# A change to a kernel

A Trainium2 kernel in raw Bass. Each change is traced through the code before it is run; then its result is given, and at the end why.

## The inputs

The reference program's inputs, by name, type and shape:

~~~text
x: float32 [625, 768]
src: int32 [10000]
dst: int32 [10000]
L0_gnn_W1s: float32 [768, 768]
L0_gnn_b1s: float32 [768]
L0_gnn_W1d: float32 [768, 768]
L0_gnn_b1d: float32 [768]
L0_gnn_attn1: float32 [8, 96]
L0_gnn_ln1_w: float32 [768]
L0_gnn_ln1_b: float32 [768]
L0_gnn_Wos: float32 [768, 768]
L0_gnn_bos: float32 [768]
L0_gnn_Wod: float32 [768, 768]
L0_gnn_bod: float32 [768]
L0_gnn_attno: float32 [1, 768]
L0_gnn_lno_w: float32 [768]
L0_gnn_lno_b: float32 [768]
~~~

## The kernel

This version passes the check below. Parts that the changes do not touch are left out, as marked.

~~~python
from contextlib import ExitStack
import concourse.bass as bass
from concourse import mybir
ALU = mybir.AluOpType
ACT = mybir.ActivationFunctionType
AX_X = mybir.AxisListType.X
F32 = mybir.dt.float32
BF16 = mybir.dt.bfloat16
I32 = mybir.dt.int32
P = 128
NODES, EDGES, DIM, HEADS = 625, 10000, 768, 8
HD = DIM // HEADS
HALF = DIM // 2
KC = DIM // P
CHUNKS = -(-NODES // P)
LAST = NODES - (CHUNKS - 1) * P
TILES = 84
GROUPS = 6
GT = 16
TPAD = GROUPS * GT
ROW = DIM + HEADS
UN = 12
TURNS = TILES // UN
GB = 6
AB = 3
FB = 4
SPLIT = (400, 360)
EB = 2
DH = 2
QW = 256
DEN = CHUNKS * DIM
SLOTS = TPAD * P
STAGE = EDGES + SLOTS
PAD_DST = 1000.0
NO = -1.0e30
EPS = 1e-5
SLOPE = 0.2
SORT_SHIFT = 16384.0
ETILES = -(-EDGES // P)
RB = 1264
RBLOCKS = ETILES * P // RB
TINY = 1e-30
ACT_LAST = (1, 3)
SRC, DST = 0, 1
ORDER = ([(SRC, c) for c in range(CHUNKS)] + [(DST, c) for c in range(CHUNKS)],
         [(SRC, 0), (DST, 0), (SRC, 1), (DST, 1)] + [(SRC, c) for c in range(2, CHUNKS)]
         + [(DST, c) for c in range(2, CHUNKS)])
RSQRT_BITS = 1597463007.0
def gat_kernel(nc, x, src, dst, w1s, b1s, w1d, b1d, attn1, ln1w, ln1b,
               wos, bos, wod, bod, attno, lnow, lnob, out):
    staged = nc.dram_tensor("staged_edges", [2, STAGE], I32, kind="Internal").ap()
    runs = nc.dram_tensor("chunk_runs", [CHUNKS, 2, SLOTS], I32, kind="Internal").ap()
    rel_rows = nc.dram_tensor("relative_dst", [TPAD, P], BF16, kind="Internal").ap()
    tables = [nc.dram_tensor(f"fs_table{l}", [NODES, ROW], F32, kind="Internal").ap() for l in range(2)]
    with ExitStack() as ctx:
        def sb(name, shape, dt):
            return ctx.enter_context(nc.sbuf_tensor(name, shape, dt))
        def sem(name):
            return ctx.enter_context(nc.semaphore(name))
# ... lines 60 to 96 left out
        rows_f = sb("rows_f", [TPAD, 2, P], F32)
        rel_b = sb("rel_b", [TPAD, P], BF16)
        end_cols = sb("end_cols", [TPAD, 2, HEADS], F32)
        src_i = sb("src_i", [P, TPAD], I32)
# ... lines 101 to 125 left out
        ps = ctx.enter_context(nc.psum_tensor("ps", [P, 4096], F32))
        def part(at, *shape):
            n = 1
            for s in shape:
                n *= s
            v = arena[:, at:at + n]
            if len(shape) == 2:
                return v.rearrange("p (a b) -> p a b", a=shape[0])
            if len(shape) == 3:
                return v.rearrange("p (a b c) -> p a b c", a=shape[0], b=shape[1])
            return v
# ... lines 137 to 182 left out
        rank_iota = sem("rank_iota")
        ranked = sem("ranked")
        rank_tile = sem("rank_tile")
        rank_copy = sem("rank_copy")
        rank_out = sem("rank_out")
        edges_sorted = sem("edges_sorted")
        run_starts = sem("run_starts")
        tile_tables = sem("tile_tables")
        runs_made = sem("runs_made")
        rel_stored = sem("rel_stored")
        rows_in = sem("rows_in")
        dstbc_in = sem("dstbc_in")
        rows_conv = sem("rows_conv")
        rows_turned = sem("rows_turned")
        src_ready = sem("src_ready")
        dst_spread = sem("dst_spread")
        spread_copied = sem("spread_copied")
        ohT_ready = sem("ohT_ready")
        x_in = [sem(f"x_in{c}") for c in range(CHUNKS)]
        ws_in = [sem(f"ws_in{a}") for a in range(2)]
        wd_in = sem("wd_in")
        bias_in = sem("bias_in")
        norm_in = sem("norm_in")
        attn_in = sem("attn_in")
        turned = [sem(f"turned{b}") for b in range(2)]
        turn_copied = [sem(f"turn_copied{b}") for b in range(2)]
        proj_ready = [sem(f"proj_ready{b}") for b in range(2)]
        proj_free = [sem(f"proj_free{b}") for b in range(2)]
        row_ready = [sem(f"row_ready{b}") for b in range(2)]
        table_stored = sem("table_stored")
        fd_ready = sem("fd_ready")
        fd_part = sem("fd_part")
        gathered = [sem(f"gathered{u}") for u in range(GB)]
        g_free = [sem(f"g_free{u}") for u in range(GB)]
        idx_set = sem("idx_set")
        f_ready = [sem(f"f_ready{b}") for b in range(FB)]
        f_free = [sem(f"f_free{b}") for b in range(FB)]
        sum_ready = sem("sum_ready")
        heads_dve = sem("heads_dve")
        heads_act = sem("heads_act")
        logits_ready = sem("logits_ready")
        logits_turned = sem("logits_turned")
        tile_max = sem("tile_max")
        ends_turned = sem("ends_turned")
        chain_ready = sem("chain_ready")
        chain_spread = sem("chain_spread")
        shifted = sem("shifted")
        ends_split = sem("ends_split")
        exped = sem("exped")
        ex_turned = sem("ex_turned")
        ex_ready = sem("ex_ready")
        ex_split = sem("ex_split")
        zeros_set = sem("zeros_set")
        agg_in = [sem(f"agg_in{b}") for b in range(AB)]
        agg_free = [sem(f"agg_free{b}") for b in range(AB)]
        agg_done = sem("agg_done")
        normed = [sem(f"normed{c}") for c in range(CHUNKS)]
        v_exp = sem("v_exp")
        pos_ready = sem("pos_ready")
        elu_used = sem("elu_used")
        xb_ready = sem("xb_ready")
        relu_done = sem("relu_done")
        last_scale = sem("last_scale")
        relu_ready = sem("relu_ready")
        h_ready = sem("h_ready")
        out_ready = [sem(f"out_ready{c}") for c in range(CHUNKS)]
        out_stored = sem("out_stored")
        dve_step = sem("dve_step")
        TURN_PS = [(2048, 2560), (3072, 3584)]
        SPREAD_PS = [3584, 3072]
        SRC_PS, DST_PS, ENDS_PS, CNT_PS = 3072, 3072 + TPAD, 3072 + 2 * TPAD, 3984
        CHAIN_PS, CARRY_PS = 1024, 1536
        HG = GROUPS // 2
        HALVES = ((0, HG * GT // UN), (HG * GT // UN, TURNS))
        assert HG * GT % UN == 0
        def nth(i, u, n, more):
            return i * (UN // n) + (u // n + more)
        def landed(i, u, phase):
            return i * (16 * (UN // GB)) + 16 * (u // GB + 1 + TILES // GB * phase)
        block = ctx.enter_context(nc.Block())
        @block.sync
        def _(sp):
            sp.wait_ge(pads_set, 3)
            sp.dma_start(keys_i[0:125, 0:80], dst.rearrange("(p n) -> p n", p=125)).then_inc(keys_in, 16)
            with nc.allow_non_contiguous_dma("the first key of the next partition"):
                sp.dma_start(keys_i[0:124, 80:81], dst[80:EDGES].rearrange("(p n) -> p n", p=124)[:, 0:1]
                             ).then_inc(keys_in, 16)
            for a, v in enumerate((src, dst)):
                sp.dma_start(staged[a, 0:EDGES].rearrange("(b n) -> b n", b=16),
                             v.rearrange("(b n) -> b n", b=16)).then_inc(staged_in, 16)
                sp.dma_start(staged[a, EDGES:STAGE].rearrange("(p n) -> p n", p=P),
                             pads[:, a, :]).then_inc(staged_in, 16)
            sp.wait_ge(staged_in, 64)
            sp.wait_ge(edges_sorted, 1)
            sp.wait_ge(run_starts, 1)
            for c in range(CHUNKS):
                frm = sp.value_load(off_i[0:1, c:c + 1], min_val=0, max_val=EDGES) if c else 0
                sp.dma_start(runs[c, :, :].rearrange("a (b n) -> a b n", b=16),
                             staged[:, bass.ds(frm, SLOTS)].rearrange("a (b n) -> a b n", b=16)
                             ).then_inc(runs_made, 16)
            sp.wait_ge(rows_conv, 5)
            sp.dma_start(rel_rows[:, :], rel_b[:, :]).then_inc(rel_stored, 16)
            for l in range(2):
                for c in range(CHUNKS):
                    n = P if c < CHUNKS - 1 else LAST
                    sp.wait_ge(row_ready[0], 5 * l + c + 1)
                    sp.dma_start(tables[l][c * P:c * P + n, :], stage_f[0:n, 0, :]).then_inc(table_stored, 16)
                if l == 0:
                    sp.wait_ge(rel_stored, 16)
                    sp.dma_start(dst_bc, rel_rows[0:TILES, :].rearrange("t e -> (t e)").partition_broadcast(P)
                                 ).then_inc(dstbc_in, 16)
                    sp.wait_ge(fd_ready, CHUNKS)
                    for k in range(KC):
                        sp.wait_ge(heads_act, 6 * (k + 1))
                        sp.dma_start(w_s[:, k, :], wos[k * P:(k + 1) * P, :]).then_inc(ws_in[0], 16)
                        sp.dma_start(w_d[:, k, :], wod[k * P:(k + 1) * P, :]).then_inc(wd_in, 16)
                    sp.dma_start(ln_w[:, :], ln1w.partition_broadcast(P)).then_inc(norm_in, 16)
                    sp.dma_start(ln_b[:, :], ln1b.partition_broadcast(P)).then_inc(norm_in, 16)
                    sp.wait_ge(logits_ready, 1)
                    sp.dma_start(attn[:, :], attno.rearrange("h d -> (h d)").partition_broadcast(P)
                                 ).then_inc(attn_in, 16)
                    sp.dma_start(bias_s[:, :], bos.partition_broadcast(P)).then_inc(bias_in, 16)
                    sp.dma_start(bias_d[:, :], bod.partition_broadcast(P)).then_inc(bias_in, 16)
                else:
                    sp.wait_ge(h_ready, CHUNKS)
                    sp.dma_start(ln_w[:, :], lnow.partition_broadcast(P)).then_inc(norm_in, 16)
                    sp.dma_start(ln_b[:, :], lnob.partition_broadcast(P)).then_inc(norm_in, 16)
            for c in range(CHUNKS):
                n = P if c < CHUNKS - 1 else LAST
                sp.wait_ge(out_ready[c], 1)
                sp.dma_start(out[c * P:c * P + n, :], v_sb[0:n, c, :]).then_inc(out_stored, 16)
            sp.wait_ge(out_stored, 16 * CHUNKS)
        @block.gpsimd
        def _(pool):
            nc.gpsimd.memset(pads[:, 0, :], 0).then_inc(pads_set, 1)
            nc.gpsimd.memset(pads[:, 1, :], int(PAD_DST)).then_inc(pads_set, 1)
            nc.gpsimd.memset(keys_i[:, 80:81], int(PAD_DST)).then_inc(pads_set, 1)
            nc.gpsimd.memset(x_sb[:, CHUNKS - 1, :], 0.0).then_inc(pads_set, 1)
            for dstt, pattern, mult in ((iota_f[:, :], [[1, P]], 0), (iota_p[:, :], [[1, 1]], 1),
                                        (iota_t[:, :], [[1, TPAD]], 0), (iota_128k[:, :], [[P, 80]], 0)):
                nc.gpsimd.iota(dstt, pattern, base=0, channel_multiplier=mult,
                               allow_small_or_imprecise_dtypes=True).then_inc(consts_set, 1)
            nc.gpsimd.memset(ones[:, :], 1.0).then_inc(consts_set, 1)
            nc.gpsimd.memset(minus_one[:, :], -1.0).then_inc(consts_set, 1)
            nc.gpsimd.memset(zero_w[:, :], 0.0).then_inc(consts_set, 1)
            nc.gpsimd.memset(zero_m[:, :], 0.0).then_inc(consts_set, 1)
            nc.gpsimd.memset(relu_sum[:, :, :], 0.0).then_inc(consts_set, 1)
            nc.gpsimd.memset(lin[:, :, :], 0.0).then_inc(consts_set, 1)
            pool.wait_ge(flag_ready, 1)
            unsorted = pool.value_load(flag_i[0:1, 0:1], min_val=0, max_val=EDGES)
            with pool.If(unsorted > 0):
                pool.wait_ge(staged_in, 64)
                with nc.allow_non_contiguous_dma("edges to columns"):
                    for a in range(2):
                        pool.dma_start(rk_col_i[:, a, :], staged[a, 0:ETILES * P]
                                       .rearrange("(t p) -> p t", p=P)).then_inc(rank_cols, 16)
                nc.gpsimd.iota(rk_iota, [[1, RB]], base=0, channel_multiplier=0,
                               allow_small_or_imprecise_dtypes=True).then_inc(rank_iota, 1)
                nc.gpsimd.iota(rk_eno, [[P, ETILES]], base=0, channel_multiplier=1,
                               allow_small_or_imprecise_dtypes=True).then_inc(rank_iota, 1)
                for b in range(RBLOCKS):
                    if b > 0:
                        pool.wait_ge(rank_used, b)
                    pool.dma_start(rk_int, staged[1, b * RB:(b + 1) * RB].partition_broadcast(P)
                                   ).then_inc(rank_blk, 16)
                pool.wait_ge(ranked, 1)
                with pool.Fori(0, ETILES) as t:
                    for a in range(2):
                        nc.gpsimd.tensor_copy(rk_idx[:, a:a + 1], rk_pos_i[:, a, bass.ds(t, 1)]
                                              ).then_inc(rank_copy, 1)
                        nc.gpsimd.tensor_copy(rk_val[:, a:a + 1], rk_col_i[:, a, bass.ds(t, 1)]
                                              ).then_inc(rank_copy, 1)
                        pool.wait_ge(rank_copy, 4 * t + 2 * a + 2)
                        pool.nop(nofuse=True)
                        nc.gpsimd.indirect_dma_start(
                            out=staged.rearrange("a (n o) -> (a n) o", o=1),
                            out_offset=bass.IndirectOffsetOnAxis(ap=rk_idx[:, a:a + 1], axis=0),
                            in_=rk_val[:, a:a + 1], in_offset=None).then_inc(rank_out, 16)
                        pool.wait_ge(rank_out, 32 * t + (16 * a + 16))
                        pool.nop(nofuse=True)
                pool.wait_ge(rank_out, 32 * ETILES)
                pool.nop(nofuse=True)
            nc.gpsimd.memset(ends[0:1, 0, 0:1], 0.0).then_inc(edges_sorted, 1)
            pool.wait_ge(runs_made, 16 * CHUNKS)
            pool.wait_ge(tile_tables, 1)
            pool.nop(nofuse=True)
            for a in range(2):
                nc.gpsimd.indirect_dma_start(
                    out=rows_i[:, a, :], out_offset=None,
                    in_=runs.rearrange("c a (t e) -> (c a t) e", e=P),
                    in_offset=bass.IndirectOffsetOnAxis(ap=run_idx[0:TPAD, a:a + 1], axis=0)
                ).then_inc(rows_in, 16)
            pool.wait_ge(src_ready, 1)
            def gathers(phase, l):
                pool.wait_ge(table_stored, 16 * CHUNKS * (l + 1))
                if phase % 2 == 0:
                    pool.wait_ge(ohT_ready, 1)
                if phase == 2:
                    pool.wait_ge(h_ready, CHUNKS)
                with pool.Fori(0, TURNS) as i:
                    for u in range(UN):
                        g = u % GB
                        pool.wait_ge(g_free[g], nth(i, u, GB, 1 + TILES // GB * phase))
                        pool.nop(nofuse=True)
                        nc.gpsimd.tensor_copy(idx_now[:, g:g + 1], src_i[:, bass.ds(i * UN + u, 1)]
                                              ).then_inc(idx_set, 1)
                        pool.wait_ge(idx_set, i * UN + (u + 1 + TILES * phase))
                        pool.nop(nofuse=True)
# ... lines 391 to 417 left out
            def copy_turned(l, n):
                for half in range(2):
                    act.wait_ge(turned[half], CHUNKS * l + n + 1)
                    nc.scalar.copy(actT[:, 3 * half:3 * half + 3, n * P:(n + 1) * P],
                                   ps[:, TURN_PS[l][half]:TURN_PS[l][half] + 3 * P]
                                   .rearrange("p (k n) -> p k n", k=3)).then_inc(turn_copied[half], 1)
            def split_fd(l, c):
                for k in range(2):
                    if k == 0:
                        at = ORDER[l].index((DST, c))
                        act.wait_ge(proj_free[at % 2], CHUNKS * l + at // 2 + 1)
                    else:
                        act.wait_ge(row_ready[1], CHUNKS * l + c + 1)
                    nc.scalar.copy(fd3[:, c, k, 0:DIM], stage_f[:, 1, 0:DIM]).then_inc(fd_part, 1)
            def elu_parts(l, c):
                pm = posm[:, c % EB, :]
                act.wait_ge(normed[c], l + 1)
                if c >= EB:
                    act.wait_ge(elu_used, CHUNKS * l + c - EB + 1)
                nc.scalar.activation(pm, v_sb[:, c, :], ACT.Relu).then_inc(relu_done, 1)
                act.wait_ge(relu_done, CHUNKS * l + c + 1)
                nc.scalar.activation(pm, pm, ACT.Identity, bias=minus_one[:, 0:1]).then_inc(relu_ready, 1)
                nc.scalar.activation(ev[:, c % EB, :], v_sb[:, c, :], ACT.Exp).then_inc(v_exp, 1)
# ... lines 441 to 495 left out
        def _(pe):
# ... lines 497 to 514 left out
            def project(l, k):
                (kind, c), b = ORDER[l][k], k % 2
                w = (w_s, w_d)[kind]
                if l == 1 and k == 1:
                    pe.wait_ge(normed[2], 1)
                if (kind, c) == (DST, 0):
# ... lines 521 to 525 left out
                for half in range(2):
                    if k == 0 and (l == 0 or half == 0):
                        pe.wait_ge(ws_in[half], 16 + 16 * KC * l)
                    for kc in range(KC):
# ... lines 530 to 533 left out
            def prepare():
                pe.wait_ge(rows_conv, 4)
                for a, at in ((0, SRC_PS), (1, DST_PS)):
                    pe.transpose(ps[:, at:at + TPAD], rows_f[:, a, :], ident[0:TPAD, 0:TPAD])
                for a, e in ((0, 0), (1, P - 1)):
                    mm = pe.matmul(ps[0:HEADS, ENDS_PS + a * TPAD:ENDS_PS + (a + 1) * TPAD], end_cols[:, a, :],
                                   ident[0:TPAD, 0:TPAD], start=True, stop=True)
                mm.then_inc(rows_turned, 1)
                spread_dst(0)
            def spread_dst(a):
                if a == 1:
                    pe.wait_ge(spread_copied, 1)
                for g in range(3):
                    lhs = spread[:, (3 * a + g) * GT:(3 * a + g + 1) * GT, :].rearrange("p t h -> p (t h)")
                    mm = pe.matmul(ps[:, SPREAD_PS[a] + g * P:SPREAD_PS[a] + (g + 1) * P], lhs, rows_f[:, 1, :],
                                   start=True, stop=True)
                mm.then_inc(dst_spread, 1)
            def feature_sums(l):
                pe.wait_ge(ohT_ready, 1)
                pe.wait_ge(tile_tables, 2)
                pe.wait_ge(proj_free[0], CHUNKS * (l + 1))
                pe.wait_ge(proj_free[1], CHUNKS * (l + 1))
                def turn(i, first):
                    for u in range(UN):
                        b = u % FB
                        c = pe.value_load(ct_i[0:1, bass.ds(i * UN + u, 1)], min_val=0, max_val=CHUNKS - 1)
                        oh = ohT[:, bass.ds(i * UN + u, 1), :].rearrange("p a e -> p (a e)")
                        if first:
                            pe.wait_ge(fd_ready, c + (1 + CHUNKS * l))
                        pe.wait_ge(f_free[b], nth(i, u, FB, 1 + TILES // FB * l))
                        mid = b * 1024 + 512
                        for lo, hi in ((0, SPLIT[l]), (SPLIT[l], ROW)):
                            at = mid - SPLIT[l] + lo
                            for k in range(3):
                                mm = pe.matmul(ps[:, at:at + hi - lo], oh,
                                               fd3[:, bass.ds(c, 1), k, lo:hi].rearrange("p a n -> p (a n)"),
                                               start=(k == 0), stop=(lo > 0 and k == 2))
                            if lo == 0:
                                pe.wait_ge(gathered[u % GB], landed(i, u, 2 * l))
                                pe.matmul(ps[:, at:at + hi], ident[:, :], gat[:, u % GB, 0:hi],
                                          start=False, stop=True)
                        mm.then_inc(f_ready[b], 1)
                turn(0, True)
                pe.wait_ge(fd_ready, CHUNKS * (l + 1))
                with pe.Fori(1, TURNS) as i:
                    turn(i, False)
            def clear(banks):
                for bank in banks:
                    pe.matmul(ps[:, bank * 512:(bank + 1) * 512], zero_w[:, :], zero_m[:, :],
                              start=True, stop=False, skip_group_check=True)
            def softmax_turns(l):
                for a in range(2):
                    pe.wait_ge(logits_ready, 2 * l + a + 1)
                    for g in range(HG):
                        t = (a * HG + g) * GT
                        mm = pe.transpose(ps[:, a * 512 + g * P:a * 512 + (g + 1) * P],
                                          logits[:, t:t + GT, :].rearrange("p t h -> p (t h)"), ident[:, :])
                    mm.then_inc(logits_turned, 1)
                pe.wait_ge(ends_split, 2 * (l + 1))
                pe.matmul(ps[0:HEADS, CHAIN_PS:CHAIN_PS + 2 * TPAD], head_of[:, :],
                          by_tile.rearrange("p g t -> p (g t)"), start=True, stop=True).then_inc(ends_turned, 1)
                pe.wait_ge(chain_ready, 2 * (l + 1))
                pe.matmul(ps[:, CARRY_PS:CARRY_PS + 2 * TPAD], head_ofT[:, :, :].rearrange("p t h -> p (t h)"),
                          srow[:, :, :].rearrange("p a t -> p (a t)"), start=True, stop=True
                          ).then_inc(chain_spread, 1)
                clear(range(4, 8))
                for a in range(2):
                    pe.wait_ge(exped, 2 * l + a + 1)
                    for g in range(HG):
                        mm = pe.transpose(ps[:, a * 512 + g * P:a * 512 + (g + 1) * P], mx[:, a * HG + g, :],
                                          ident[:, :])
                    mm.then_inc(ex_turned, 1)
            def aggregate(l):
                clear(range(2, 4))
                pe.wait_ge(ex_ready, 2 * (l + 1))
                clear(range(2))
                def turn(i):
                    for u in range(UN):
                        b, g = u % AB, u % GB
                        c = pe.value_load(ct_i[0:1, bass.ds(i * UN + u, 1)], min_val=0, max_val=CHUNKS - 1)
                        pe.wait_ge(agg_in[b], nth(i, u, AB, 1 + TILES // AB * l))
                        for q in range(DIM // QW):
                            rhs = prods[:, b, q * QW:(q + 1) * QW] if l == 0 else gat[:, g, q * QW:(q + 1) * QW]
                            mm = pe.matmul(ps[:, bass.ds(c * DIM + q * QW, QW)], onehot[:, b, :], rhs,
                                           start=False, stop=False, skip_group_check=True)
                        mm.then_inc(g_free[g], 1)
                        pe.matmul(ps[:, bass.ds(c * (3 * HEADS) + DEN, 3 * HEADS)], onehot_b[:, b, :],
                                  ex3[:, bass.ds(i * UN + u, 1), :, :].rearrange("p t a h -> p (t a h)"),
                                  start=False, stop=False, skip_group_check=True).then_inc(agg_free[b], 1)
                for a, turns in enumerate(HALVES):
                    pe.wait_ge(ex_split, 2 * l + a + 1)
                    with pe.Fori(*turns) as i:
                        turn(i)
                for bank in range(8):
                    mm = pe.matmul(ps[:, bank * 512:bank * 512 + 1], zero_w[:, :], zero_m[:, 0:1],
                                   start=False, stop=True, skip_group_check=True)
                mm.then_inc(agg_done, 1)
            for l in range(2):
                turned_up_to = -1
                for k in range(-2, 2 * CHUNKS):
                    if k >= 0:
                        project(l, k)
                    while k + 2 < 2 * CHUNKS and ORDER[l][k + 2][1] > turned_up_to:
                        if l == 0 and k == -1:
                            break
                        turned_up_to += 1
                        turn_input(l, turned_up_to)
                    if l == 0 and k == -2:
                        pe.wait_ge(stats_ready, 5)
                        pe.matmul(ps[:, CNT_PS:CNT_PS + 5], ones[0:125, :], stat[0:125, :], start=True, stop=True
                                  ).then_inc(counts_ready, 1)
                    if l == 0 and k == 1:
                        prepare()
                    if l == 0 and k == 2:
                        spread_dst(1)
                feature_sums(l)
                softmax_turns(l)
                aggregate(l)
        @block.vector
        def _(dve):
            steps = [0]
            def link(ins):
                dve.wait_ge(dve_step, mark(ins))
            def mark(ins):
                steps[0] += 1
                ins.then_inc(dve_step, 1)
                return steps[0]
            v = nc.vector
            for s in (*g_free, *f_free):
                dve.sem_inc(s, 1)
            dve.wait_ge(consts_set, 10)
            v.tensor_scalar(ident[:, :], iota_f[:, :], iota_p[:, 0:1], None, ALU.is_equal).then_inc(ident_set, 1)
            dve.wait_ge(ident_set, 1)
            link(v.memset(off[:, 0:1], 0.0))
            link(v.memset(off[:, 5:6], float(EDGES)))
            link(v.memset(run_step[:, 0:1], 0.0))
            link(v.memset(tile0[:, 0:1], 0.0))
            link(v.memset(brow[:, :, :], NO))
            link(v.tensor_reduce(tile_of[:, :], ident[:, :].rearrange("p (t h) -> p t h", h=HEADS), AX_X, ALU.add))
            link(v.tensor_reduce(head_of[:, :], ident[:, :].rearrange("p (t h) -> p h t", h=HEADS), AX_X, ALU.add))
            link(v.tensor_copy(head_ofT[:, :, :], ident[0:HEADS, 0:HEADS].rearrange("p (o h) -> p o h", o=1)
                               .to_broadcast([HEADS, GT, HEADS])))
            dve.wait_ge(keys_in, 32)
            link(v.tensor_copy(keys[0:125, :], keys_i[0:125, :]))
            v.scalar_tensor_tensor(out=junk[0:125, 0, :], in0=keys[0:125, 0:80], scalar=0.0, in1=keys[0:125, 1:81],
                                   op0=ALU.add, op1=ALU.is_gt, accum_out=stat[0:125, 0:1]).then_inc(stats_ready, 1)
            for c in range(1, CHUNKS):
                v.tensor_scalar(junk[0:125, c, :], keys[0:125, 0:80], float(c * P), None, ALU.is_lt,
                                ALU.add, accum_out=stat[0:125, c:c + 1]).then_inc(stats_ready, 1)
            dve.wait_ge(counts_ready, 1)
            v.tensor_copy(flag_i[:, :], ps[:, CNT_PS:CNT_PS + 1]).then_inc(flag_ready, 1)
            link(v.tensor_copy(off[:, 1:5], ps[:, CNT_PS + 1:CNT_PS + 5]))
            v.tensor_copy(off_i[:, :], off[:, :]).then_inc(run_starts, 1)
            link(v.tensor_tensor(seg_n[:, :], off[:, 1:6], off[:, 0:5], ALU.subtract))
            for c in range(CHUNKS):
                n = mark(v.tensor_scalar(junk[:, 5 + c, :], iota_128k[:, :], seg_n[:, c:c + 1], None, ALU.is_lt,
                                         ALU.add, accum_out=seg_t[:, c:c + 1]))
            dve.wait_ge(dve_step, n)
            n = mark(v.tensor_scalar(run_step[:, 1:5], seg_t[:, 0:4], -1.0, 2.0 * TPAD, ALU.mult, ALU.add))
            link(v.tensor_tensor_scan(tile0[:, 1:6], ones[:, 0:5], seg_t[:, :], 0.0, ALU.mult, ALU.add))
            n = mark(v.scalar_tensor_tensor(out=tile_p[:, 0:5], in0=tile0[:, 0:5], scalar=iota_p[:, 0:1],
                                            in1=run_step[:, :], op0=ALU.is_le, op1=ALU.mult, accum_out=run_base[:, :]))
            link(v.tensor_scalar(tile_p[:, 5:10], tile0[:, 0:5], iota_p[:, 0:1], None, ALU.is_le, ALU.add,
                                 accum_out=chunk_p[:, :]))
            for a in range(2):
                n = mark(v.tensor_scalar(run_idx[:, a:a + 1], run_base[:, :], iota_p[:, 0:1], float(a * TPAD),
                                         ALU.add, ALU.add))
            dve.wait_ge(dve_step, n)
            v.tensor_scalar(chunk_p[:, :], chunk_p[:, :], -1.0, float(P), ALU.add, ALU.mult).then_inc(tile_tables, 1)
            link(v.tensor_scalar(ct[:, :], iota_t[0:HEADS, :], tile0[0:HEADS, 1:2], None, ALU.is_ge))
            for c in range(2, CHUNKS):
                link(v.scalar_tensor_tensor(out=ct[:, :], in0=iota_t[0:HEADS, :], scalar=tile0[0:HEADS, c:c + 1],
                                            in1=ct[:, :], op0=ALU.is_ge, op1=ALU.add))
            v.tensor_copy(ct_i[:, :], ct[0:1, :]).then_inc(tile_tables, 1)
            dve.wait_ge(flag_ready, 1)
            unsorted = dve.value_load(flag_i[0:1, 0:1], min_val=0, max_val=EDGES)
            with dve.If(unsorted > 0):
                dve.wait_ge(rank_cols, 32)
                dve.wait_ge(rank_iota, 2)
                v.tensor_copy(rk_kcol, rk_col_i[:, 1, :]).then_inc(rank_iota, 1)
                dve.wait_ge(rank_iota, 3)
                v.scalar_tensor_tensor(out=rk_kcol, in0=rk_kcol, scalar=SORT_SHIFT, in1=rk_eno,
                                       op0=ALU.mult, op1=ALU.add).then_inc(rank_iota, 1)
                for b in range(RBLOCKS):
                    dve.wait_ge(rank_blk, 16 * (b + 1))
                    dve.wait_ge(rank_iota, 4 + 3 * b)
                    v.tensor_copy(rk_key, rk_int).then_inc(rank_iota, 1)
                    dve.wait_ge(rank_iota, 5 + 3 * b)
                    v.scalar_tensor_tensor(out=rk_key, in0=rk_key, scalar=SORT_SHIFT, in1=rk_iota,
                                           op0=ALU.mult, op1=ALU.add).then_inc(rank_iota, 1)
                    dve.wait_ge(rank_iota, 6 + 3 * b)
                    with dve.Fori(0, ETILES) as t:
                        v.tensor_scalar(rk_out, rk_key, rk_kcol[:, bass.ds(t, 1)], None, ALU.is_lt, ALU.add,
                                        accum_out=rk_cnt[:, bass.ds(t + b * ETILES, 1)]).then_inc(rank_tile, 1)
                        dve.wait_ge(rank_tile, t + (1 + b * ETILES))
                    v.tensor_scalar(rk_kcol, rk_kcol, float(-RB), None, ALU.add).then_inc(rank_iota, 1)
                    dve.wait_ge(rank_iota, 7 + 3 * b)
                    v.tensor_copy(scrap[0:1, 0:1], rk_kcol[0:1, 0:1]).then_inc(rank_used, 1)
                dve.wait_ge(rank_used, RBLOCKS)
                v.tensor_reduce(rk_pos, rk_cnt.rearrange("p (b t) -> p t b", b=RBLOCKS), AX_X, ALU.add
                                ).then_inc(rank_iota, 1)
                dve.wait_ge(rank_iota, 5 + 3 * RBLOCKS)
                v.tensor_copy(rk_pos_i[:, 0, :], rk_pos).then_inc(rank_iota, 1)
                v.tensor_scalar(rk_pos_i[:, 1, :], rk_pos, float(STAGE), None, ALU.add).then_inc(ranked, 1)
            link(v.memset(cont[:, 0:1], 0.0))
            def evacuate(l, k):
                (kind, c), b = ORDER[l][k], k % 2
                row, bias = stage_f[:, kind, :], (bias_s, bias_d)[kind]
                if k == 0:
                    dve.wait_ge(bias_in, 32 * (l + 1))
                    dve.wait_ge(attn_in, 16 * (l + 1))
                dve.wait_ge(proj_ready[b], CHUNKS * l + k // 2 + 1)
                if c > 0 or l > 0:
                    dve.wait_ge(*((table_stored, 16 * (CHUNKS * l + c)), (fd_ready, CHUNKS * l + c))[kind])
                v.tensor_tensor(row[:, 0:DIM].rearrange("p (a n) -> p a n", a=2),
                                ps[:, b * 1024:(b + 1) * 1024].rearrange("p (a n) -> p a n", a=2)[:, :, 0:HALF],
                                bias[:, :].rearrange("p (a n) -> p a n", a=2), ALU.add).then_inc(proj_free[b], 1)
                dve.wait_ge(proj_free[b], CHUNKS * l + k // 2 + 1)
                by_head = prod.rearrange("p (h d) -> p h d", h=HEADS)
                if kind == SRC:
                    link(v.tensor_tensor(prod, row[:, 0:DIM], attn[:, :], ALU.mult))
                    v.tensor_reduce(row[:, DIM:ROW], by_head, AX_X, ALU.add).then_inc(row_ready[0], 1)
                    return
                multiplied = mark(v.tensor_tensor(prod, row[:, 0:DIM], attn[:, :], ALU.mult))
                p0, p1, p2 = (fd3[:, c, a, :] for a in range(3))
                dve.wait_ge(fd_part, 2 * (CHUNKS * l + c) + 1)
                v.tensor_tensor(row[:, 0:DIM], row[:, 0:DIM], p0[:, 0:DIM], ALU.subtract).then_inc(row_ready[1], 1)
                dve.wait_ge(dve_step, multiplied)
                tail = slice(DIM, ROW)
                link(v.tensor_reduce(row[:, tail], by_head, AX_X, ALU.add))
                link(v.tensor_copy(p0[:, tail], row[:, tail]))
                link(v.tensor_tensor(row[:, tail], row[:, tail], p0[:, tail], ALU.subtract))
                link(v.tensor_copy(p1[:, tail], row[:, tail]))
                v.tensor_tensor(p2[:, tail], row[:, tail], p1[:, tail], ALU.subtract)
                dve.wait_ge(fd_part, 2 * (CHUNKS * l + c) + 2)
                v.tensor_tensor(p2[:, 0:DIM], row[:, 0:DIM], p1[:, 0:DIM], ALU.subtract).then_inc(fd_ready, 1)
            def tile_rows():
                dve.wait_ge(rows_in, 32)
                dve.wait_ge(tile_tables, 2)
                v.tensor_copy(rows_f[:, 0, :], rows_i[:, 0, :]).then_inc(rows_conv, 1)
                v.tensor_scalar(rows_f[:, 1, :], rows_i[:, 1, :], chunk_p[0:TPAD, 0:1], None, ALU.subtract
                                ).then_inc(rows_conv, 1)
                dve.wait_ge(rows_conv, 2)
                for a, e in ((0, 0), (1, P - 1)):
                    v.tensor_copy(end_cols[:, a, :], rows_f[:, 1, e:e + 1].to_broadcast([TPAD, HEADS])
                                  ).then_inc(rows_conv, 1)
                v.tensor_copy(rel_b[:, :], rows_f[:, 1, :]).then_inc(rows_conv, 1)
            def tile_columns():
                n = TPAD
                dve.wait_ge(rows_turned, 1)
                v.tensor_copy(src_i[:, :], ps[:, SRC_PS:SRC_PS + n]).then_inc(src_ready, 1)
                link(v.tensor_copy(dst_rel[:, :], ps[:, DST_PS:DST_PS + n]))
                link(v.tensor_copy(ends[:, :, :], ps[0:HEADS, ENDS_PS:ENDS_PS + 2 * n].rearrange("p (a t) -> p a t", a=2)))
                dve.wait_ge(dst_spread, 1)
                v.tensor_copy(dst_ht[:, 0:3, :], ps[:, SPREAD_PS[0]:SPREAD_PS[0] + HALF]
                              .rearrange("p (g e) -> p g e", g=3)).then_inc(spread_copied, 1)
                link(v.tensor_tensor(single[:, :], ends[:, 0, :], ends[:, 1, :], ALU.is_equal))
                link(v.tensor_tensor(cont[:, 1:n], ends[:, 0, 1:n], ends[:, 1, 0:n - 1], ALU.is_equal))
                link(v.tensor_tensor(tmp_row[:, 1:n], ct[:, 1:n], ct[:, 0:n - 1], ALU.is_equal))
                link(v.tensor_tensor(cont[:, 1:n], cont[:, 1:n], tmp_row[:, 1:n], ALU.mult))
                cp = chain_pen
                link(v.memset(cp[:, :, :], 0.0))
                link(v.tensor_tensor(cp[:, 0, 1:n], single[:, 0:n - 1], cont[:, 1:n], ALU.mult))
                link(v.tensor_copy(cp[:, 1, 1:n], cont[:, 1:n]))
                link(v.tensor_tensor(cp[:, 2, 0:n - 1], single[:, 1:n], cont[:, 1:n], ALU.mult))
                link(v.tensor_copy(cp[:, 3, 0:n - 1], cont[:, 1:n]))
                link(v.tensor_scalar(cp[:, :, :], cp[:, :, :], -NO, NO, ALU.mult, ALU.add))
            def scan_penalties():
                dve.wait_ge(dst_spread, 2)
                v.tensor_copy(dst_ht[:, 3:6, :], ps[:, SPREAD_PS[1]:SPREAD_PS[1] + HALF]
                              .rearrange("p (g e) -> p g e", g=3)).then_inc(spread_copied, 1)
                dve.wait_ge(spread_copied, 2)
                d = dst_ht
                ends_of = lambda e: d[:, :, e:e + 1].to_broadcast([P, GROUPS, P])
                v.memset(pen[:, 0, :, 0:1], 1.0)
                v.memset(pen[:, 1, :, P - 1:P], 1.0)
                v.tensor_tensor(pen[:, 0, :, 1:P], d[:, :, 1:P], d[:, :, 0:P - 1], ALU.not_equal)
                v.tensor_tensor(pen[:, 1, :, 0:P - 1], d[:, :, 1:P], d[:, :, 0:P - 1], ALU.not_equal)
                v.tensor_tensor(pen[:, 2, :, :], d[:, :, :], ends_of(0), ALU.not_equal)
                link(v.tensor_tensor(pen[:, 3, :, :], d[:, :, :], ends_of(P - 1), ALU.not_equal))
                flat = pen[:, :, :, :].rearrange("p a g e -> p (a g e)")
                link(v.tensor_scalar(flat, flat, NO, None, ALU.mult))
            def fd_onehots():
                dve.wait_ge(dstbc_in, 16)
                v.tensor_scalar(ohT[:, :, :].rearrange("p t e -> p (t e)"), dst_bc, iota_p[:, 0:1], None,
                                ALU.is_equal).then_inc(ohT_ready, 1)
            def edge_logits(l):
                def turn(i, first):
                    for u in range(UN):
# ... lines 823 to 831 left out
                        v.tensor_tensor(lin[:, bass.ds(t, 1), :].rearrange("p a h -> p (a h)"),
                                        ps[:, at + DIM:at + ROW], gat[:, g, DIM:ROW], ALU.add
                                        ).then_inc(g_free[g], 1)
                        if l == 0 and not (first and u == 0):
                            sum_heads(t - 1, (u - 1) % UN, i if u else i - 1)
                        weigh(i, t, u, first and u < 2)
                def weigh(i, t, u, early):
                    b = u % FB
                    dve.wait_ge(sum_ready, t + (1 + TILES * l))
                    if l == 0 and not early:
                        dve.wait_ge(heads_act, t - 1)
                    acc = dict(accum_out=relu_sum[:, bass.ds(t, 1), 0:1].rearrange("p a o -> p (a o)")) if l else {}
                    at = b * 1024 + 512 - SPLIT[l]
                    v.scalar_tensor_tensor(out=prods[:, u % 2, :], in0=ps[:, at:at + DIM], scalar=0.0,
                                           in1=attn[:, :], op0=ALU.max, op1=ALU.mult, **acc).then_inc(f_free[b], 1)
                def sum_heads(t, u, i):
                    dve.wait_ge(f_free[u % FB], nth(i, u, FB, 2))
                    v.tensor_reduce(relu_sum[:, bass.ds(t, 1), 0:DH].rearrange("p a h -> p (a h)"),
                                    prods[:, u % 2, 0:DH * HD].rearrange("p (h d) -> p h d", h=DH), AX_X, ALU.add
                                    ).then_inc(heads_dve, 1)
# ... lines 852 to 879 left out
                def forwards(a):
                    dve.wait_ge(logits_turned, 2 * l + a + 1)
                    return mark(v.tensor_tensor_scan(flat(mx, a), flat(pen[:, 0, :, :], a), turned_logits(a),
                                                     NO, ALU.add, ALU.max))
                def backwards(a):
                    return mark(v.tensor_tensor_scan(flat(mx2, a)[:, ::-1], flat(pen[:, 1, :, :], a)[:, ::-1],
                                                     flat(mx, a)[:, ::-1], NO, ALU.add, ALU.max))
# ... lines 887 to 920 left out
                def split_ex(a):
                    at = slice(a * HG * GT, (a + 1) * HG * GT)
                    dve.wait_ge(ex_ready, 2 * l + a + 1)
                    e = ex[:, at, :] if l == 0 else ex[:, at, 0:1].to_broadcast([P, HG * GT, HEADS])
                    p0, p1, p2 = (ex3[:, at, k, :] for k in range(3))
                    link(v.tensor_copy(p0, e))
                    link(v.tensor_tensor(ex_rest[:, at, :], e, p0, ALU.subtract))
                    link(v.tensor_copy(p1, ex_rest[:, at, :]))
                    v.tensor_tensor(p2, ex_rest[:, at, :], p1, ALU.subtract).then_inc(ex_split, 1)
# ... lines 930 to 936 left out
                            v.tensor_scalar(onehot[:, b, :], iota_f[:, :], dst_rel[:, bass.ds(t, 1)], None,
                                            ALU.is_equal)
                            dve.wait_ge(gathered[g], landed(i, u, 1))
                            v.tensor_tensor(prods[:, b, :].rearrange("p (h d) -> p h d", h=HEADS),
                                            gat[:, g, 0:DIM].rearrange("p (h d) -> p h d", h=HEADS),
                                            ex[:, bass.ds(t, 1), :].rearrange("p a h -> p h a")
                                            .to_broadcast([P, HEADS, HD]), ALU.mult).then_inc(agg_in[b], 1)
                        else:
                            dve.wait_ge(gathered[g], landed(i, u, 3))
                            v.tensor_scalar(onehot[:, b, :], iota_f[:, :], dst_rel[:, bass.ds(t, 1)],
                                            ex[:, bass.ds(t, 1), 0:1].rearrange("p a o -> p (a o)"),
                                            ALU.is_equal, ALU.mult).then_inc(agg_in[b], 1)
                for a, turns in enumerate(HALVES):
                    split_ex(a)
                    with dve.Fori(*turns) as i:
                        turn(i)
            def moments(c):
                for a in range(2):
                    n = mark(v.bn_stats(bn6[:, c, a, :], v_sb[:, c, a * HALF:(a + 1) * HALF]))
                dve.wait_ge(dve_step, n)
                return mark(v.bn_aggr(mv[:, c, :], bn6[:, c, :, :].rearrange("p a s -> p (a s)")))
            def inverse_deviation(cols):
                y, y2, ve = rstd[:, cols], newton[:, cols], var_e[:, cols]
                link(v.tensor_scalar(ve, mv[:, cols, 1], EPS, None, ALU.add))
                link(v.tensor_scalar(y.bitcast(I32), ve.bitcast(I32), -0.5, RSQRT_BITS, ALU.mult, ALU.add))
                for _ in range(3):
                    link(v.tensor_tensor(y2, y, y, ALU.mult))
                    link(v.scalar_tensor_tensor(out=y2, in0=y2, scalar=-0.5, in1=ve, op0=ALU.mult, op1=ALU.mult))
                    link(v.scalar_tensor_tensor(out=y, in0=y2, scalar=1.5, in1=y, op0=ALU.add, op1=ALU.mult))
            def divide(c):
                v.tensor_tensor(v_sb[:, c, :].rearrange("p (h d) -> p h d", h=HEADS),
                                ps[:, c * DIM:(c + 1) * DIM].rearrange("p (h d) -> p h d", h=HEADS),
                                rden[:, c * HEADS:(c + 1) * HEADS].rearrange("p (h o) -> p h o", o=1)
                                .to_broadcast([P, HEADS, HD]), ALU.mult).then_inc(normed[c], 1)
            def elu(l, c):
                dve.wait_ge(v_exp, CHUNKS * l + c + 1)
                pm = posm[:, c % EB, :]
                if l == 0 and c == 0:
                    dve.wait_ge(relu_ready, 1)
                    link(v.tensor_tensor(pm, pm, x_sb[:, 0, :], ALU.add))
                elif l == 0:
                    dve.wait_ge(pos_ready, c)
                else:
                    dve.wait_ge(relu_ready, CHUNKS + c + 1)
                v.scalar_tensor_tensor(out=v_sb[:, c, :], in0=ev[:, c % EB, :], scalar=1.0,
                                       in1=posm[:, c % EB, :], op0=ALU.min, op1=ALU.add).then_inc(elu_used, 1)
            def scale(c):
                return mark(v.scalar_tensor_tensor(out=v_sb[:, c, :], in0=v_sb[:, c, :], scalar=mv[:, c, 0:1],
                                                   in1=ln_w[:, :], op0=ALU.subtract, op1=ALU.mult))
            def shift(l, c):
                return v.scalar_tensor_tensor(out=v_sb[:, c, :], in0=v_sb[:, c, :], scalar=rstd[:, c:c + 1],
                                              in1=ln_b[:, :] if l == 0 else x_sb[:, c, :],
                                              op0=ALU.mult, op1=ALU.add)
            def norm(c):
                dve.wait_ge(elu_used, c + 1)
                dve.wait_ge(dve_step, moments(c))
                scaled = scale(c)
                inverse_deviation(slice(c, c + 1))
                dve.wait_ge(dve_step, scaled)
                shift(0, c).then_inc(h_ready, 1)
            def denominators(l):
                dve.wait_ge(agg_done, l + 1)
                link(v.tensor_reduce(rden[:, :].rearrange("p (c h) -> p c h", c=CHUNKS),
                                     ps[:, DEN:DEN + CHUNKS * 3 * HEADS].rearrange("p (c a h) -> p c h a", c=CHUNKS, a=3),
                                     AX_X, ALU.add))
                link(v.tensor_scalar(rden[:, :], rden[:, :], TINY, None, ALU.max))
                link(v.reciprocal(rden[:, :], rden[:, :]))
            def last_nodes():
                for c in range(CHUNKS):
                    elu(1, c)
                    if c > 0:
                        dve.wait_ge(elu_used, CHUNKS + c)
                        moments(c - 1)
                dve.wait_ge(elu_used, 2 * CHUNKS)
                dve.wait_ge(dve_step, moments(CHUNKS - 1))
                dve.wait_ge(norm_in, 64)
                for c in range(CHUNKS):
                    scaled = scale(c)
                inverse_deviation(slice(0, CHUNKS))
                dve.wait_ge(dve_step, scaled)
                dve.wait_ge(xb_ready, CHUNKS)
                for c in range(CHUNKS):
                    done = mark(shift(1, c))
                    if c > 0:
                        dve.wait_ge(dve_step, before)
                        moments(c - 1)
                    before = done
                dve.wait_ge(dve_step, before)
                dve.wait_ge(dve_step, moments(CHUNKS - 1))
                inverse_deviation(slice(0, CHUNKS))
                v.scalar_tensor_tensor(out=shift_by[:, :], in0=mv[:, :, 0], scalar=-1.0, in1=rstd[:, :],
                                       op0=ALU.mult, op1=ALU.mult).then_inc(last_scale, 1)
                for c in range(CHUNKS):
                    if c not in ACT_LAST:
                        v.tensor_scalar(v_sb[:, c, :], v_sb[:, c, :], mv[:, c, 0:1], rstd[:, c:c + 1],
                                        ALU.subtract, ALU.mult).then_inc(out_ready[c], 1)
            link(v.tensor_copy(spread, ident[0:TPAD, 0:TPAD].rearrange("p (t o) -> p t o", o=1)
                               .to_broadcast([TPAD, TPAD, HEADS])))
            for g in range(2 * CHUNKS):
                evacuate(0, g)
                if g == 0:
                    tile_rows()
                if g == 1:
                    tile_columns()
                if g == 2:
                    scan_penalties()
                if g == 6:
                    fd_onehots()
            edge_logits(0)
            softmax(0)
            aggregation_inputs(0)
            denominators(0)
            dve.wait_ge(norm_in, 32)
            for c in (0, 1, 4):
                divide(c)
            elu(0, 0)
            norm(0)
            for c in (2, 3):
                divide(c)
            for c in range(1, 3):
                elu(0, c)
                norm(c)
            for c in range(3, CHUNKS):
                evacuate(1, c - 3)
                elu(0, c)
                norm(c)
            for g in range(CHUNKS - 3, 2 * CHUNKS):
                evacuate(1, g)
            edge_logits(1)
            softmax(1)
            aggregation_inputs(1)
            denominators(1)
            for c in range(CHUNKS):
                divide(c)
            last_nodes()
_INS = ['x', 'src', 'dst', 'L0_gnn_W1s', 'L0_gnn_b1s', 'L0_gnn_W1d', 'L0_gnn_b1d', 'L0_gnn_attn1',
        'L0_gnn_ln1_w', 'L0_gnn_ln1_b', 'L0_gnn_Wos', 'L0_gnn_bos', 'L0_gnn_Wod', 'L0_gnn_bod',
        'L0_gnn_attno', 'L0_gnn_lno_w', 'L0_gnn_lno_b']
_OUTS = [((NODES, DIM), 'float32')]
def kernel(**inputs):
    import numpy as _np
    import concourse.bacc as _bacc
    from concourse import mybir as _mybir
    from concourse.bass_utils import run_bass_kernel_spmd as _run
    nc = _bacc.Bacc("TRN2", target_bir_lowering=False, num_devices=1)
    arrays, args = {}, []
    for name in _INS:
        a = _np.ascontiguousarray(inputs[name])
        arrays[f"in_{name}_dram"] = a
        args.append(nc.dram_tensor(f"in_{name}_dram", a.shape, _mybir.dt.from_np(a.dtype), kind="ExternalInput").ap())
    for i, (shape, dtype) in enumerate(_OUTS):
        dt = _mybir.dt.from_np(_np.dtype(dtype))
        args.append(nc.dram_tensor(f"out_{i}_dram", shape, dt, kind="ExternalOutput").ap())
    gat_kernel(nc, *args)
    r = _run(nc, [arrays], core_ids=[0])
    got = tuple(r.results[0][f"out_{i}_dram"] for i in range(len(_OUTS)))
    return got[0]
~~~

## The check

Each version is built for the chip and then run in the instruction-level simulator with its race detector on. The run must end, and the outputs must be finite and agree with the reference within bounds. A version can fail by a data race, a semaphore race, a deadlock, NaN or inf, wrong values, a read of memory that it has not written, or a refusal by the build. The simulator fills memory that was never written with NaN and refuses most reads of bytes that still belong to an earlier tile.

## Change 1, to the kernel above

~~~diff
--- before.py
+++ after.py
@@ -280,13 +280,14 @@
                 sp.dma_start(runs[c, :, :].rearrange("a (b n) -> a b n", b=16),
                              staged[:, bass.ds(frm, SLOTS)].rearrange("a (b n) -> a b n", b=16)
                              ).then_inc(runs_made, 16)
-            sp.wait_ge(rows_conv, 5)
-            sp.dma_start(rel_rows[:, :], rel_b[:, :]).then_inc(rel_stored, 16)
             for l in range(2):
                 for c in range(CHUNKS):
                     n = P if c < CHUNKS - 1 else LAST
                     sp.wait_ge(row_ready[0], 5 * l + c + 1)
                     sp.dma_start(tables[l][c * P:c * P + n, :], stage_f[0:n, 0, :]).then_inc(table_stored, 16)
+                    if l == 0 and c == 1:
+                        sp.wait_ge(rows_conv, 5)
+                        sp.dma_start(rel_rows[:, :], rel_b[:, :]).then_inc(rel_stored, 16)
                 if l == 0:
                     sp.wait_ge(rel_stored, 16)
                     sp.dma_start(dst_bc, rel_rows[0:TILES, :].rearrange("t e -> (t e)").partition_broadcast(P)
@@ -642,9 +643,9 @@
                         pe.wait_ge(stats_ready, 5)
                         pe.matmul(ps[:, CNT_PS:CNT_PS + 5], ones[0:125, :], stat[0:125, :], start=True, stop=True
                                   ).then_inc(counts_ready, 1)
-                    if l == 0 and k == 1:
+                    if l == 0 and k == 2:
                         prepare()
-                    if l == 0 and k == 2:
+                    if l == 0 and k == 3:
                         spread_dst(1)
                 feature_sums(l)
                 softmax_turns(l)
@@ -1034,11 +1035,11 @@
                                .to_broadcast([TPAD, TPAD, HEADS])))
             for g in range(2 * CHUNKS):
                 evacuate(0, g)
-                if g == 0:
+                if g == 1:
                     tile_rows()
-                if g == 1:
+                if g == 2:
                     tile_columns()
-                if g == 2:
+                if g == 3:
                     scan_penalties()
                 if g == 6:
                     fd_onehots()
~~~

### Trace

1. The hunks in order.
   - SP: `rows_conv` wait and `rel_rows` store (`rel_stored`) move from before the table loop to after the store of l=0, c=1.
   - PE: `prepare()` moves from k=1 to k=2, `spread_dst(1)` from k=2 to k=3 (PSUM banks 6 and 7; `rows_turned`, `dst_spread`).
   - DVE: `tile_rows`, `tile_columns`, `scan_penalties` move to g=1, 2, 3 (`rows_f`, `rel_b`, `src_i`, `dst_ht`, `pen`).

2. Can SP stall DVE before `tile_rows` runs? `evacuate(0, 1)` has c=1 and waits `table_stored` 16. SP issues the c=0 store after the runs DMAs and `row_ready[0]` 1, which `evacuate(0, 0)` gives. Nothing about `rows_conv` stands before that store now. `row_ready[0]` 2 follows from `evacuate(0, 1)`, so the c=1 store goes out, and only then does SP wait `rows_conv` 5. DVE is by then in `tile_rows`, which needs `rows_in` 32 and `tile_tables` 2. Both `tile_tables` increments precede the evacuations, and Pool's gathers need `runs_made` 80, all issued earlier by SP. Both sides advance.

3. Does the later `rel_rows` store hold up g=2 or g=3? `evacuate(0, 2)` waits `table_stored` 32: stores 0 and 1 are both issued before the `rowsconv` point. That name should read `rows_conv`; its five increments all come from `tile_rows` at g=1, before `evacuate(0, 2)`. `evacuate(0, 3)` waits 48, met by the c=2 store, issued after the `rel_rows` store. No cycle appears.

4. PE against DVE, by hand.
   - k=2: `project(0, 2)` needs projection buffer 0, freed by `evacuate(0, 0)`; the wait itself is in a partly omitted function. Then `prepare` waits `rows_conv` 4, which DVE gives after `evacuate(0, 1)`, needing only projection 1, earlier on PE.
   - DVE g=2: `evacuate(0, 2)` needs projection 2, already issued ahead of `prepare`. `tile_columns` then waits `rows_turned` 1 and `dst_spread` 1, both from `prepare`.
   - k=3: projection 3 reuses buffer 1, freed at g=1. `spread_dst(1)` waits `spread_copied` 1 from `tile_columns` at g=2.
   - g=3: `evacuate(0, 3)` needs projection 3, ahead of `spread_dst(1)`; `scan_penalties` then waits `dst_spread` 2.
   Each wait points to earlier work.

5. Do PSUM banks collide? Projections use columns 0 to 2047, banks 0–3; layer-0 turns use 2048 and 2560, banks 4 and 5. `prepare` writes 3072–3455 (bank 6) and 3584–3967 (bank 7). The Trainium skill makes simultaneous access by two engines to one bank and quadrant an error. `tile_columns` reads bank 6 after `rows_turned`, while PE may be writing bank 7; it reads bank 7 after `dst_spread` 1. `spread_dst(1)` rewrites bank 6 only after `spread_copied`, raised after the bank 6 reads. Input turn 4 falls at k=2 before `prepare`, in banks 4 and 5. Bank 7's count columns at 3984 were read before the evacuations. The banks stay apart.

6. Could `feature_sums` reach banks 6 and 7 early? It waits `ohT_ready`, from `fd_onehots` at g=6, after `scan_penalties` at g=3 has linked its reads. That order remains.

7. Arena aliases: the layout lines are left out. Could the `dst_bc` DMA overwrite `spread`, `dst_ht` or other tables still in use? SP issues it after `row_ready[0]` 5, from `evacuate(0, 4)`, and `scan_penalties` at g=3 still precedes that on DVE, having waited `dst_spread` 2, so PE's reads of `spread` are done too. New neighbours of the helpers are evacuations 1, 2 and 3, all SRC, touching the same `prod` and `stage_f[:, 0]` as evacuations 0, 1, 2. `fd3` is first written for k=5, whose projection follows `spread_dst(1)` on PE.

8. Is `rel_rows` complete before its readback? `sp.wait_ge(rel_stored, 16)` still precedes the `dst_bc` load, and one DMA feeds that semaphore. `table_stored` is not shared with it. `rows_f`, read by `spread_dst(1)`, has no later writer printed.

9. Does Pool suffer from later `src_ready`? It waits for that and then `table_stored` 80; DVE consumes no gather issued after these waits before `edge_logits`. ACT's sequence is partly omitted, but its printed waits concern turns, `proj_free` and `row_ready`, none moved.

10. Forecast: all three engines slip by the same one step. The riskiest access is the `dst_bc` load over arena space, closed by `row_ready[0]` 5 coming after `scan_penalties`. A pass is expected; omitted lines leave a small doubt.

Verdict before the run: it passes the check (chance of passing: 91 in 100).

### Result

The version passed the check.

## Why change 1 passed

A near version deadlocked:

~~~text
DeadlockException: Deadlock detected!
simulate(): machine quiescent with 42 timeline(s) still parked — deadlock:
  core 0 I-112: parked on SemWait { wait: SyncWait { sync_type: semaphore, id: 123, ant_name: Some("rows_conv"), wait_mode: sem_ge_imm, wait_value: Some(5), wait_reg: None }, receive_overhead_ns: 0 }
  core 0 I-1154: parked on SemWait { wait: SyncWait { sync_type: semaphore, id: 147, ant_name: Some("proj_free1"), wait_mode: sem_ge_imm, wait_value: Some(3), wait_reg: None }, receive_overhead_ns: 8 }
[cut]
~~~

From that version to this one:

~~~diff
--- before.py
+++ after.py
@@ -281,6 +281,4 @@
                              staged[:, bass.ds(frm, SLOTS)].rearrange("a (b n) -> a b n", b=16)
                              ).then_inc(runs_made, 16)
-            sp.wait_ge(rows_conv, 5)
-            sp.dma_start(rel_rows[:, :], rel_b[:, :]).then_inc(rel_stored, 16)
             for l in range(2):
                 for c in range(CHUNKS):
@@ -288,4 +286,7 @@
                     sp.wait_ge(row_ready[0], 5 * l + c + 1)
                     sp.dma_start(tables[l][c * P:c * P + n, :], stage_f[0:n, 0, :]).then_inc(table_stored, 16)
+                    if l == 0 and c == 1:
+                        sp.wait_ge(rows_conv, 5)
+                        sp.dma_start(rel_rows[:, :], rel_b[:, :]).then_inc(rel_stored, 16)
                 if l == 0:
                     sp.wait_ge(rel_stored, 16)
~~~

The riskiest place is the order of two waits on SP. `tile_rows` now runs at g=1, after `evacuate(0, 1)`, which has c=1 and waits `table_stored` 16. Only SP's store of chunk 0 supplies that value.

In the near version `sp.wait_ge(rows_conv, 5)` still stands ahead of the table loop. SP parks there before issuing any table store; DVE parks in `evacuate(0, 1)` on `table_stored`, so it never reaches `tile_rows`, the only source of the `rows_conv` increments. The message shows `rows_conv` parked at 5, which is SP's wait. The other printed park, `proj_free1` at 3, matches ACT's wait in `split_fd(0, 0)`, starved behind DVE: increment 3 on that semaphore comes from `evacuate(0, 5)`. The DVE park is in the part cut off.

Here the wait sits under `if l == 0 and c == 1:`, after the chunk 1 store. The chunk 0 store needs only `row_ready[0]` 1 from `evacuate(0, 0)`, so `evacuate(0, 1)` passes, `row_ready[0]` reaches 2, and `tile_rows` runs. The rule comes from the code: each engine meets its waits in program order, so a wait must not precede the work its producer needs. The original kernel was safe with the early wait because `tile_rows` ran at g=0, where no `table_stored` wait applies.

The trace in hindsight. The forecast was right. Step 2 decided it: it named the `table_stored` 16 wait and noted that nothing about `rows_conv` stands before the chunk 0 store any more, which is exactly what the near version lacks. Step 9 reaches a sound result from a list that is too short: ACT's printed waits also include `normed`, `elu_used` and `relu_done` in `elu_parts`; "none moved" holds for all of them, and the count 16 * 5 = 80 holds. Step 10's "same one step" is true of PE and DVE only: on SP the wait and the `rel_rows` store move past two table stores. Step 4 rests partly on the left-out body of `project`, step 5 on the left-out `turn_input`, step 7 on the unprinted arena layout. The pass settles those doubts for the simulator; no chip run is shown.

To carry over. When a helper is moved behind later work on one engine, check every other engine's wait on that helper's semaphore: it must not stand ahead of an action that the later work itself waits for.
